# A change to a kernel

A Trainium2 kernel in raw Bass. Each change is traced through the code before it is run; then its result is given, and at the end why.

## The inputs

From the reference program:

~~~python
kernel_name = 'mk_xattn_ffn_d1_seqx_r4_b57ee9'
~~~

The reference program's inputs, by name, type and shape:

~~~text
x: float32 [32, 256, 256]
ctx_1024: float32 [32, 256, 256]
fside_Bx1xSxS2_0: float32 [32, 1, 256, 256]
L0_xattn_Wq: float32 [1024, 256]
L0_xattn_Wk: float32 [1024, 256]
L0_xattn_Wv: float32 [1024, 256]
L0_xattn_Wo: float32 [256, 1024]
L0_ffn_input_ids: int32 [2, 128]
L0_ffn_gate_w: float32 [16, 256]
L0_ffn_gate_b: float32 [16]
L0_ffn_w13: float32 [16, 256, 256]
L0_ffn_w2: float32 [16, 256, 128]
L0_ffn_w13_s: float32 [256, 256]
L0_ffn_w2_s: float32 [256, 128]
~~~

## The kernel

This version passes the check below. Parts that the changes do not touch are left out, as marked.

~~~python
from contextlib import ExitStack
import concourse.bass as bass
from concourse import mybir
F32 = mybir.dt.float32
F32R = mybir.dt.float32r
U32 = mybir.dt.uint32
I32 = mybir.dt.int32
BF16 = mybir.dt.bfloat16
ALU = mybir.AluOpType
ACT = mybir.ActivationFunctionType
AXX = mybir.AxisListType.X
P = 128
EPS = 1e-5
TOPK = 4
ROUTE_SCALE = 2.5
BIG = 3.0e38
DMA = 16
# ... lines 18 to 20 left out
BATCH_TOKENS = 256
# ... lines 22 to 24 left out
GROUP_START = [sum(GROUP_BATCHES[:g]) for g in range(GROUPS + 1)]
EARLY = GROUP_START[-1] - 1
SET_BATCHES = 2
SET_TILES = SET_BATCHES * BATCH_TILES
SETS = GROUP_START[-1] // SET_BATCHES
GROUP_SETS = [n // SET_BATCHES for n in GROUP_BATCHES]
FIRST_SET = [start // SET_BATCHES for start in GROUP_START]
# ... lines 32 to 35 left out
def units_filled(s):
    rows = (s - FIRST_SET[group_of(s)] + 1) * SET_BATCHES * BATCH_TOKENS * TOPK
# ... lines 38 to 47 left out
        self.sem, self.count = sem, 0
# ... lines 49 to 59 left out
    def tile(self, n):
        return self.tiles[n % self.size]
    def sem(self, n):
        return self.sems[n % self.size]
    def wait(self, eng, n):
        eng.wait_ge(self.sem(n), DMA * (n // self.size + 1))
def f32(ap):
    return ap.bitcast(F32)
# ... lines 68 to 71 left out
class Shared:
    def __init__(self, ctx, nc, B, S, D, n_exp):
        def sb(name, shape, dt=F32):
            return ctx.enter_context(nc.sbuf_tensor(name, shape, dt))
        def sem(name):
            return ctx.enter_context(nc.semaphore(name))
        self.ident = sb("ident", [P, P])
# ... lines 79 to 81 left out
        self.rows = Ring(sb, sem, "rows", 5, [P, S // P, D], F32)
# ... lines 83 to 103 left out
        self.raw = [(w[:, 1, 512:512 + D // P * h1], w[:, 0, 512 + D:512 + 2 * D]) for w in spare]
        self.raw += [(block[:, 0:D // P * h1], block[:, D // P * h1:D // P * h1 + D]) for block in self.blocks]
        self.x_third = [nc.alloc_sbuf_tensor_at(f"x_third{n}", [P, D // P, S], F32R, offset=wv_at + 4 * ((2 * n + 1) * ATTENTION_WIDTH + 512))
                        for n in range(2)]
        self.gate_third = nc.alloc_sbuf_tensor_at("gate_third", [P, S // P, EXPERT_WIDTH], F32, offset=wv_at + 4 * (512 + D))
        self.sw13 = [w[:, :, 0:2 * EXPERT_WIDTH + n_exp] for w in self.wv]
        self.hidden_third = [w[:, :, 288:288 + P] for w in self.wv]
# ... lines 111 to 116 stand in the diff
                            for g in range(GROUPS)]
        self.xn_rows = nc.dram_tensor("xn_rows", [EARLY, S, D], F32, kind="Internal").ap()
        self.router = Router(ctx, nc, self)
# ... lines 120 to 139 left out
class Router:
    LEAD = N_EXPERTS // 2
    def __init__(self, ctx, nc, shared):
        def sb(what, shape, dt=F32):
            return ctx.enter_context(nc.sbuf_tensor("r_" + what, shape, dt))
        def sem(what):
            return ctx.enter_context(nc.semaphore("r_" + what))
        self.shared = shared
# ... lines 148 to 158 left out
        self.ends = sb("ends", [P, SETS, N_EXPERTS])
# ... lines 160 to 245 left out
    def place(self, eng, chain, s, k):
        opens = s in FIRST_SET
        rank, count = self.pos[s % 2][:, 0:SET_TILES, :], self.pos[s % 2][:, SET_TILES, :]
        ends, room, following = self.ends[:, s, :], self.room[:, :], self.following[:, :]
# ... lines 250 to 320 left out
    def tabulate(self, dve, g):
        ends = self.ends[:, FIRST_SET[g]:FIRST_SET[g + 1], :].rearrange("p s e -> p (s e)")
# ... lines 323 to 342 left out
    shared.attention_operands = operands
def emit_attention(nc, shared, block, ident_dram, gate_wT, gate_b, iota, x, ctxT, mask, wqT, wkT, wvT, woT, x2, w13_sT, w2_sT, w13T, w2T):
    B, S, D = x.shape
    INNER = wqT.shape[1]
    DH = 64
    H = INNER // DH
    NT = S // P
    NK = D // P
    NP = H // 2
    NE = INNER // P
    G = B * H
    EXP_LAG, T_LAG, PV_LAG, SUM_LAG = 1, 3, 4, 5
# ... lines 355 to 357 left out
    BN_STEPS, AG_STEP, XN_STEPS, XT_STEP = (0, 2), 4, (8, 9), 10
# ... lines 359 to 370 stand in the diff
    PLACED = max(PLACES) + 1
# ... lines 372 to 389 left out
    shared.scattered_before = scattered
# ... lines 391 to 396 left out
    with ExitStack() as ctx:
        def sb(name, shape, dt=F32):
            return ctx.enter_context(nc.sbuf_tensor(name, shape, dt))
        def sem(name):
            return ctx.enter_context(nc.semaphore(name))
        def pair_of(name, shape):
            return sb(name + "_hi", shape, F32R), sb(name + "_lo", shape, F32R)
# ... lines 404 to 406 left out
        wo = pair_of("wo", [P, NE, D])
# ... lines 408 to 423 left out
        ident = shared.ident
        def x_tile(name, shape, dt):
            return {"x_in0": shared.rows.tile(3), "x_in1": shared.rows.tile(4)}.get(name) or sb(name, shape, dt)
        x_in = Ring(x_tile, sem, "x_in", 4, [P, NT, D], F32)
        c_in = Ring(sb, sem, "c_in", 2, [P, NK, S], F32)
# ... lines 429 to 431 left out
        xn = shared.rows.tile(2)
# ... lines 433 to 435 left out
        att = pair_of("att", [P, NE, S])
        att_sum = [sb(f"att_sum{i}", [P, S]) for i in range(2)]
# ... lines 438 to 461 left out
        sv = Ring(sb, sem, "sv", 2, [P, NT, D], F32)
        COPIES = P // (2 * N_EXPERTS)
        gate = sb("gate_parts", [P, NK, COPIES, 2 * N_EXPERTS], F32R)
# ... lines 465 to 468 left out
        veps2, rstd2 = sb("veps2", [P, NT]), sb("rstd2", [P, NT])
# ... lines 470 to 476 stand in the diff
        s_olo, s_small, s_sum = sem("s_olo"), sem("s_small"), sem("s_sum")
# ... lines 478 to 480 left out
        s_pj, s_hi, s_pjfree = sem("s_pj"), sem("s_hi"), sem("s_pjfree")
        s_S, s_T, s_PV = sem("s_S"), sem("s_T"), sem("s_PV")
        s_max, s_exp, s_rinv, s_norm = sem("s_max"), sem("s_exp"), sem("s_rinv"), sem("s_norm")
        s_pthi, s_ptlo, s_atthi, s_attlo = sem("s_pthi"), sem("s_ptlo"), sem("s_atthi"), sem("s_attlo")
        s_bn, s_agg, s_veps, s_rstd, s_xn = sem("s_bn"), sem("s_agg"), sem("s_veps"), sem("s_rstd"), sem("s_xn")
        s_chi, s_clo = sem("s_chi"), sem("s_clo")
        uses, number = {}, {}
        def use(step, what):
            number[what] = len(number)
            uses.setdefault(step, []).append(what)
# ... lines 491 to 512 stand in the diff
            for part, at in enumerate(V_STEPS):
                n, late = divmod(g - at, H)
                if late == 0 and n < B and (n or at >= 0):
                    use(g, ("v", n, part))
                if g == part and at < 0:
                    use(g, ("v", 0, part))
        steps = range(max(uses) + 1)
        def start_up(weight, part):
# ... lines 521 to 523 left out
            part(first[0])
            for i in range(K_HERE[0], Q_HERE[0]):
                weight(i)
            for what in first[1:]:
                part(what)
            for i in range(Q_HERE[0], V_HERE[0]):
# ... lines 530 to 535 stand in the diff
            return slice(a * DH, (a + 1) * DH)
        def stacked_here(eng, pair, a):
            eng.wait_ge(s_qkst[pair % 2][a], 2 * DMA * (pair // 2 + 1))
        shared.banks_read = [(s_pjfree, max(n for n in number.values() if n % 2 == i) + 1) for i in range(2)]
        shared.finished = [(s_pj, len(number)), (shared.s_warm, 1), (router.s_weight, SETS - 1), (s_attlo, G // 2)]
        @block.sync
        def _(sp):
            def load_x(n):
                if n < B:
                    if n >= x_in.size:
                        sp.wait_ge(s_x2out[n % x_in.size], DMA * (n // x_in.size))
                        sp.wait_ge(s_xn2, NT * (min(n - x_in.size, EARLY - 1) + 1))
                    sp.dma_start(x_in.tile(n)[:, :, :], x[n].rearrange("(p t) d -> p t d", p=P)).then_inc(x_in.sem(n), DMA)
# ... lines 549 to 555 left out
            def load_mask(n):
                if n < B:
                    if n >= 2:
                        sp.wait_ge(s_max, H * (n - 1))
# ... lines 560 to 570 left out
            def stack(pair):
                src, to = qk_sp[qk_buf(pair)], qk_st[pair % 2]
                sp.wait_ge(s_pjfree, number[("q", pair)] + 1)
                if pair == 0:
                    sp.wait_ge(s_qkz, 4)
                for a in range(2):
                    if pair >= 2:
                        sp.wait_ge(s_S, 2 * (pair - 2) + a + 1)
                    sp.dma_start(f32(to[half(a), a, :, :]), f32(src[half(a), K_HI:Q_LO, :])).then_inc(s_qkst[pair % 2][a], DMA)
                    sp.dma_start(f32(to[half(1 - a), a, 0:2, :]), f32(src[half(a), K_HI:Q_LO + 1:Q_LO, :])).then_inc(
                        s_qkst[pair % 2][a], DMA)
            def store(b):
                sp.wait_ge(s_pjfree, number[("wo", b, WO_LAST)] + 1)
# ... lines 584 to 612 left out
            sp.wait_ge(s_wlo, ways.index(x_in.tile(1)) + 1)
# ... lines 614 to 619 left out
            for g in steps:
# ... lines 621 to 635 left out
                if g == SHARED_STEP - 6:
                    sp.wait_ge(s_clo, B)
# ... lines 638 to 640 left out
                    sp.wait_ge(s_pj, number[("xT", B - 1)] + 1)
                    sp.dma_start(xn[:, :, :], shared.xn_rows[0].rearrange("(p t) d -> p t d", p=P)).then_inc(shared.s_first_rows[0], DMA)
                    for n in range(2):
                        kept = B - x_in.size + n
                        sp.wait_ge(s_x2out[n], DMA * (kept // x_in.size + 1))
                        sp.wait_ge(s_xn2, NT * (kept + 1))
                        sp.dma_start(x_in.tile(n)[:, :, :], shared.xn_rows[n + 1].rearrange("(p t) d -> p t d", p=P)).then_inc(
                            shared.s_first_rows[n + 1], DMA)
                if g == WEIGHTS_STEP - 4:
                    sp.wait_ge(s_pj, number[("v", B - 1, 2 * NT - 1)] + 1)
                    for n in range(2):
                        shared.load_weights(sp, n, w13T, w2T)
                if 0 <= g - WEIGHTS_STEP < 4:
                    sp.wait_ge(s_pj, number[("q", B * NP - 1)] + 1)
                    for n in range(2 * (g - WEIGHTS_STEP) + 2, 2 * (g - WEIGHTS_STEP) + 4):
                        shared.load_weights(sp, n, w13T, w2T)
# ... lines 657 to 663 stand in the diff
        def _(pool):
            pool.memset(mhalf[:, :], -0.5).then_inc(s_const, 1)
# ... lines 666 to 678 left out
            def split_context(b):
                if b >= 2:
                    pool.wait_ge(s_pj, max(number[("k", b * NP - NP - 1)], number[("v", b - 2, 2 * NT - 1)]) + 1)
                c_in.wait(pool, b)
                pool.tensor_copy(cT[b % 2][0][:, :, :], c_in.tile(b)[:, :, :]).then_inc(s_chi, 1)
            def split_context_low(b):
                hi, lo = cT[b % 2]
                pool.wait_ge(s_chi, b + 1)
                pool.tensor_tensor(lo[:, :, :], c_in.tile(b)[:, :, :], f32(hi[:, :, :]), ALU.subtract).then_inc(s_clo, 1)
            def att_lo(pair):
                pool.wait_ge(s_atthi, pair + 1)
                j = pair % NP
                pool.tensor_tensor(att[1][:, j, :], att_sum[pair % 2][:, :], f32(att[0][:, j, :]), ALU.subtract).then_inc(s_attlo, 1)
# ... lines 692 to 701 left out
            def apply_norm2(b, t):
                if t == 0:
                    pool.wait_ge(s_rstd2, b + 1)
                    if b >= 2:
                        pool.wait_ge(shared.s_xnout[b % 2], DMA * (b // 2))
                        pool.wait_ge(s_pj, number[("rT", b - 2)] + 1)
                pool.tensor_scalar(xn2[b % 2][:, t, :], x_in.tile(b)[:, t, :], mv2[:, t, 0:1], rstd2[:, t:t + 1],
                                   ALU.subtract, ALU.mult).then_inc(s_xn2, 1)
            def scatter(b, t, j):
                g = sum(b >= start for start in GROUP_START[1:GROUPS])
                if t + j == 0:
                    if b % SET_BATCHES == 0:
                        pool.wait_ge(router.s_slot, b // SET_BATCHES + 1)
# ... lines 715 to 722 left out
            for g in range(G):
                b, h = divmod(g, H)
                if wo_weight(g) is not None:
# ... lines 726 to 728 left out
                    pool.tensor_tensor(lo, staged(i), f32(hi), ALU.subtract).then_inc(s_olo, 1)
# ... lines 730 to 738 left out
                if h == CS_STEPS[0] and b + 1 < B:
                    split_context(b + 1)
                if h == CS_STEPS[1] and b + 1 < B:
# ... lines 742 to 750 stand in the diff
                        pool.wait_ge(s_pjfree, number[("rk", s)] + 1)
# ... lines 752 to 758 stand in the diff
            def bank(what):
                n = number[what]
# ... lines 761 to 763 left out
            def fill(what):
# ... lines 765 to 778 left out
                elif kind == "lg":
                    if n == 0:
                        pe.wait_ge(s_gatelo, 1)
                    pe.wait_ge(s_pjfree, number[("rT", n)] + 1)
# ... lines 783 to 786 left out
                elif kind == "lt":
                    pe.wait_ge(s_pjfree, number[("lg", min((n + 1) * SET_BATCHES, EARLY) - 1)] + 1)
# ... lines 789 to 800 left out
                elif kind == "q":
                    b, j = divmod(n, NP)
                    if b == 0 and j % (NP // 2) == 0:
                        pe.wait_ge(s_wlo, Q_HERE[2 * j // NP])
                    pe.wait_ge(s_pjfree, number[("xT", b)] + 1)
# ... lines 806 to 809 left out
                elif kind == "k":
                    b, j = divmod(n, NP)
                    if b == 0 and j % (NP // 2) == 0:
                        pe.wait_ge(s_wlo, K_HERE[2 * j // NP])
# ... lines 814 to 818 left out
                else:
# ... lines 820 to 823 left out
                    for k in range(first, end):
                        pe.wait_ge(s_attlo, n * NP + k + 1)
                        last = split_products(pe, ps[:, 0:D], [a[:, k, t * P:(t + 1) * P] for a in att],
                                              [w[:, k, :] for w in wo], k == first, k == end - 1)
                last.then_inc(s_pj, 1)
            def scores(g):
                pair, a = divmod(g, 2)
                plain, stacked = qk_sp[qk_buf(pair)], qk_st[pair % 2]
                stacked_here(pe, pair, a)
                if g >= 2:
                    pe.wait_ge(s_max, g - 1)
# ... lines 835 to 839 left out
            def transpose_probs(g):
# ... lines 841 to 844 left out
                for t in range(NT):
# ... lines 846 to 851 stand in the diff
                pe.wait_ge(s_ptlo, g + 1)
                if a == 0 and j % (NP // 2) == 0:
                    pe.wait_ge(s_pjfree, number[("v", b, NT - 1 if j == 0 else 2 * NT - 1)] + 1)
                if g >= 2:
                    pe.wait_ge(s_sum, g - 1)
                for k in range(NT):
                    for part in range(2):
                        last = pe.matmul(pV[g % 2][:, 0:S], V[:, k, j, 2 * a:2 * a + 2, :],
                                         PT[g % PT_RING][part][:, k, :], start=k + part == 0, stop=k == NT - 1 and part == 1)
# ... lines 861 to 864 left out
            for g in steps:
# ... lines 866 to 876 stand in the diff
                for what in todo[2:]:
                    fill(what)
        @block.scalar
        def _(act):
            def weight_hi(i):
                act.wait_ge(s_stage[i], DMA)
                act.activation(chunks[i][1][0], staged(i), ACT.Copy).then_inc(s_whi, 1)
            def hi_part(what):
# ... lines 885 to 887 left out
                act.wait_ge(s_pj, number[what] + 1)
                ps = pj[number[what] % 2]
                if kind == "xT":
                    if n >= 2:
                        act.wait_ge(s_pj, number[("q", (n - 1) * NP - 1)] + 1)
                    last = act.activation(xnT[n % 2][0][:, :, :], ps[:, :].rearrange("p (k s) -> p k s", k=NK), ACT.Copy)
                elif kind == "rT":
                    if n:
                        act.wait_ge(s_pj, number[("lg", n - 1)] + 1)
                    last = act.activation(xrT[0][:, :, :], ps[:, :].rearrange("p (k s) -> p k s", k=NK), ACT.Copy)
                elif kind == "v":
                    half_at, t = divmod(what[2], NT)
                    if n and t == 0:
                        act.wait_ge(s_PV, (n - 1) * H + (half_at + 1) * H // 2)
                    j = half_at * NP // 2
                    last = act.activation(V[:, t, j:j + NP // 2, 0:4:3, :],
                                          ps[:, :].rearrange("p (j a d) -> p j a d", a=2, d=DH), ACT.Copy)
                else:
                    if n >= QK_RING:
# ... lines 907 to 912 stand in the diff
                    weight_hi(i)
# ... lines 914 to 916 left out
                if 0 <= n < G:
                    act.wait_ge(s_max, n + 1)
# ... lines 919 to 925 left out
                n = g - SUM_LAG
                if 0 <= n < G:
                    pair, a = divmod(n, 2)
                    act.wait_ge(s_PV, n + 1)
# ... lines 930 to 937 stand in the diff
                    act.wait_ge(s_T, m + 1)
# ... lines 939 to 953 stand in the diff
                                   ACT.Copy).then_inc(s_gatehi, 1)
                if g == SHARED_STEP:
                    act.wait_ge(s_pj, number[("v", B - 1, 2 * NT - 1)] + 1)
                    act.wait_ge(shared.s_sw, 2 * DMA)
                    act.activation(shared.sw13[0][:, :, 0:2 * EXPERT_WIDTH], c_in.tiles[0][:, :, :], ACT.Copy)
                    act.activation(shared.sw13[0][:, :, 2 * EXPERT_WIDTH:], shared.gate[:, :, :], ACT.Copy)
                    act.activation(shared.sw2[0], c_in.tiles[1][:, 0, :], ACT.Copy).then_inc(shared.s_swhi, 1)
                if g in SET_FROM:
                    t = SET_FROM.index(g)
                    act.wait_ge(s_pjfree, number[("lt", t)] + 1)
# ... lines 964 to 966 left out
        def _(dve):
            his = [0]
            def statistics(b, t):
                if t == 0:
                    x_in.wait(dve, b)
                dve.bn_stats(st6[:, t, :], x_in.tile(b)[:, t, :]).then_inc(s_bn, 1)
# ... lines 973 to 977 left out
            def apply_norm(b, t):
                if t == 0:
                    dve.wait_ge(s_rstd, b + 1)
                    if b:
                        dve.wait_ge(s_pj, number[("xT", b - 1)] + 1)
                dve.tensor_scalar(xn[:, t, :], x_in.tile(b)[:, t, :], mv[:, t, 0:1], rstd[:, t:t + 1],
                                  ALU.subtract, ALU.mult).then_inc(s_xn, 1)
            def statistics2(b, t):
                dve.wait_ge(s_pjfree, number[("wo", b, NT + t)] + 1)
                if b and t == 0:
                    dve.wait_ge(s_xn2, NT * b)
                dve.bn_stats(st62[:, t, :], x_in.tile(b)[:, t, :]).then_inc(s_bn2, 1)
# ... lines 990 to 994 left out
            def lo_part(what):
                kind, n = what[0], what[1]
                ps = pj[number[what] % 2]
                if kind == "lg":
                    dve.wait_ge(s_pj, number[what] + 1)
# ... lines 1000 to 1050 left out
            def weight_lo(i):
                hi, lo = chunks[i][1]
                dve.wait_ge(s_whi, i + 1)
                dve.tensor_tensor(lo, staged(i), f32(hi), ALU.subtract).then_inc(s_wlo, 1)
# ... lines 1055 to 1060 left out
            for g in steps:
                b, h = divmod(g, H)
                if 0 <= g < G:
# ... lines 1064 to 1069 left out
                    if g >= E_RING:
                        dve.wait_ge(s_T, g - E_RING + 1)
# ... lines 1072 to 1075 left out
                    last.then_inc(s_max, 1)
                if 0 <= g - EXP_LAG < G:
                    inverse_sums(g - EXP_LAG)
                n = g - SUM_LAG
                if 0 <= n < G:
                    pair, a = divmod(n, 2)
                    dve.wait_ge(s_small, n + 1)
# ... lines 1083 to 1097 stand in the diff
                    if h in BN_STEPS:
                        statistics(b + 1, BN_STEPS.index(h))
# ... lines 1100 to 1117 left out
                if g == SHARED_STEP + 1:
                    dve.wait_ge(shared.s_swhi, 1)
                    for at, source in ((slice(0, 2 * EXPERT_WIDTH), c_in.tiles[0]), (slice(2 * EXPERT_WIDTH, None), shared.gate)):
# ... lines 1121 to 1127 stand in the diff
def count_of(kind, units):
    return sum(u[0] == kind for u in units)
# ... lines 1130 to 1133 left out
def emit_experts(nc, shared, block, x2, w13T, w2T, out):
    B, S, D = x2.shape
    N_EXP = w13T.shape[0]
    INTER = w2T.shape[1]
    NT, NK = S // P, D // P
    H1 = 2 * INTER
    LAST = B - 1
# ... lines 1141 to 1148 left out
    waiting = [b for b in range(B) if b not in PARKED]
    for g in range(GROUPS):
        for k in range(PAIRS_OF[g]):
            units.append(("sorted", g, k))
            while len(waiting) > ENDING and first_c[g] + k + 1 >= sorted_before(waiting[0] // SET_BATCHES) + 4 * (waiting[0] % SET_BATCHES) + 2:
# ... lines 1154 to 1156 left out
    assert count_of("dense", units) == B
    U = len(units)
    at_dense = {u[1]: i for i, u in enumerate(units) if u[0] == "dense"}
    at_sorted = {first_c[u[1]] + u[2]: i for i, u in enumerate(units) if u[0] == "sorted"}
# ... lines 1161 to 1169 stand in the diff
    TABLE_AT = LATE_RANKS[SETS - 1] + LATE_STEPS + 1
    scattered = shared.scattered_before
    BATCH_STEPS, SCATTER_FROM = 4, 10
    scatter_at, fetch_at, at = {}, {}, SCATTER_FROM
    for b in range(scattered, B):
        if b // SET_BATCHES in LATE_RANKS:
# ... lines 1176 to 1195 left out
    PARK, SUM = "park", "sum"
    uses = []
    for b in range(B):
        i, first, last = at_dense[b], gather_of[b * NT], gather_of[b * NT + 1]
# ... lines 1200 to 1227 left out
    def works(i):
        return 0 <= i < U and units[i][0] != "none"
# ... lines 1230 to 1237 left out
    with ExitStack() as ctx:
        def sb(name, shape, dt=F32):
            return ctx.enter_context(nc.sbuf_tensor(name, shape, dt))
        def sem(name):
            return ctx.enter_context(nc.semaphore(name))
        def pair_of(name, shape):
            return sb(name + "_hi", shape, F32R), sb(name + "_lo", shape, F32R)
# ... lines 1245 to 1252 left out
        NLN = len(x_ln)
        READY = len(shared.s_first_rows)
        s_xln = shared.s_first_rows + [sem(f"e_xln{n}") for n in range(READY, NLN)]
# ... lines 1256 to 1266 left out
        acc = [blocks[7 - n // 2 * 4][:, n % 2 * NT * D:(n % 2 + 1) * NT * D].rearrange("p (t d) -> p t d", d=D) for n in range(IN_BLOCKS)]
        KEPT_ROWS = NACC - LATER - 1
        acc += [sb(f"acc{n}", [P, NT, D]) for n in range(IN_BLOCKS, KEPT_ROWS)] + [shared.rows.tile(1)]
        OWN = NACC - LATER - 2
        s_accin, s_accout = [sem(f"e_accin{n}") for n in range(OWN)], [sem(f"e_accout{n}") for n in range(OWN)]
        s_accin[2:2], s_accout[2:2] = [shared.s_gate, shared.s_sw], [shared.s_rows_out[LATER], shared.s_ident]
# ... lines 1273 to 1279 stand in the diff
        NHT = len(hT)
        NYS = 3
        YS_BLOCK = 4
        raw_in = {n: max(e for e in range(N_EXP) if shared.raw_slot(e) == len(shared.wv) + n) for n in range(len(blocks))}
        ys = [blocks[YS_BLOCK + n].rearrange("p (t d) -> p t d", d=D) for n in range(NYS)]
# ... lines 1285 to 1293 left out
        stored = DMA * B // len(shared.s_rows_out)
        loaded_before = [0, 0, 3 * DMA, 2 * DMA] + [0] * (OWN - 2) + [DMA] + [DMA * len(range(scattered + n, LAST, 2)) for n in range(2)]
        stored_before = [0, 0, stored, DMA] + [0] * (OWN - 2) + [stored] * LATER
        assert len(acc) == NACC and LATER_FROM > LATE_AT
        st6, mv = sb("est", [P, NT, 6]), sb("emv", [P, NT, 2])
# ... lines 1299 to 1306 stand in the diff
        s_const = sem("e_const")
# ... lines 1308 to 1314 stand in the diff
        s_rank, s_placed = sem("e_rank"), sem("e_placed")
        s_et = [sem(f"e_et{g}") for g in range(GROUPS)]
        s_cadd, s_chain = sem("e_cadd"), sem("e_chain")
        def hidden_at(i):
            return pR if i - 6 > LATE_RANKS[SET] and turned(i) % 2 else pH
# ... lines 1320 to 1350 left out
        def acc_here(eng, use):
            n = acc_of[use]
            eng.wait_ge(s_accin[n], loaded_before[n] + DMA * (acc_turn[use] + 1))
# ... lines 1354 to 1458 left out
        def _(pool):
# ... lines 1460 to 1473 left out
            def scatter(b, t, j):
# ... lines 1475 to 1484 left out
                rows = xn_last if b == LAST else to_scatter[n % 2]
                pool.indirect_dma_start(
                    out=sorted_rows[g], out_offset=bass.IndirectOffsetOnAxis(ap=shared.slot[:, b * NT + t, j:j + 1], axis=0),
                    in_=rows[:, t, :], in_offset=None).then_inc(shared.s_scat[g][b % 2], DMA)
# ... lines 1489 to 1522 left out
        def _(pe):
            def transposed(i):
                u = units[i]
                if is_last(i):
                    pe.wait_ge(s_norm, NORMED)
                    rows = xn_last
                elif u[0] == "dense":
                    m = before_last.index(u[1])
                    pe.wait_ge(s_xln[m % NLN], DMA * (m // NLN + 1))
                    rows = x_ln[m % NLN]
                else:
                    c = sorted_number(i)
                    q = c // 2
# ... lines 1536 to 1545 stand in the diff
                last.then_inc(s_T, 1)
            experts = {}
            def gate_up(i):
                u, w = units[i], worked(i)
# ... lines 1550 to 1555 stand in the diff
                    for half in range(2):
                        for k in range(NK):
                            last = split_products(pe, pG[w % 2][:, half, :], [w13s[:, k, half * INTER:(half + 1) * INTER] for w13s in sw13],
                                                  [a[:, k, :] for a in xT[w % NXT]], k == 0, k == NK - 1)
# ... lines 1560 to 1595 left out
            def down(i):
# ... lines 1597 to 1610 left out
                        right = [w2e[:, bass.ds(experts[u[1], 2 * u[2] + t], 1), :] for w2e in w2]
                    last = split_products(pe, pY[w % 2][:, t, :], [a[:, t, :] for a in hT[w % NHT]], right, True, True)
# ... lines 1613 to 1619 stand in the diff
                if is_sorted(i - 2):
                    hidden_T(i - 2)
                if works(i - 4):
                    down(i - 4)
                for s, at in LATE_RANKS.items():
# ... lines 1625 to 1627 left out
        def _(act):
            ATTENTION_INPUT_FROM = 6
            def weight_hi(e):
                shared.weights_here(act, e)
                if e == ATTENTION_INPUT_FROM:
                    for n in range(4):
                        act.wait_ge(shared.s_rows_out[n], DMA * (B // 4))
                a = shared.raw_weights(e)[0]
                act.activation(split13(e, 0), a, ACT.Copy).then_inc(s_whi, 1)
            def x_hi(i):
                w = worked(i)
                act.wait_ge(s_T, w + 1)
# ... lines 1640 to 1643 left out
                act.activation(xT[w % NXT][0][:, :, :], pT[w % 2][:, :, :], ACT.Copy).then_inc(s_xhi, 1)
# ... lines 1645 to 1649 left out
            def keep_logits(i):
                w = worked(i)
                act.wait_ge(s_GU, w + 1)
                act.activation(router.sc[SET % 2][:, NT:2 * NT, :], pR[:, 0:NT * N_EXP].rearrange("p (t e) -> p t e", t=NT), ACT.Copy).then_inc(s_lg, 1)
            def hidden_hi(i):
# ... lines 1655 to 1658 left out
                act.activation(hT[w % NHT][0][:, :, :], hidden_source(i), ACT.Copy).then_inc(s_hhi, 1)
            def evict(i):
# ... lines 1661 to 1668 left out
                act.activation(ys[q % NYS][:, quad_tiles(c), :], pY[w % 2][:, :, :], ACT.Copy).then_inc(s_ysp, 1)
# ... lines 1670 to 1674 left out
                last.then_inc(s_norm, 1)
            attention_done(act)
# ... lines 1677 to 1683 stand in the diff
                if works(i):
                    if is_last(i):
                        keep_logits(i)
                    gate_silu(i)
                if works(i - 2):
# ... lines 1689 to 1695 left out
        def _(dve):
# ... lines 1697 to 1701 left out
            def weight_lo(e):
                dve.wait_ge(s_whi, e + 1)
                dve.tensor_tensor(split13(e, 1), shared.raw_weights(e)[0], f32(split13(e, 0)), ALU.subtract).then_inc(s_w13lo, 1)
# ... lines 1705 to 1716 left out
            def x_lo(i):
                w = worked(i)
                dve.wait_ge(s_xhi, w + 1)
# ... lines 1720 to 1722 left out
                dve.tensor_tensor(lo[:, :, :], pT[w % 2][:, :, :], f32(hi[:, :, :]), ALU.subtract).then_inc(s_xlo, 1)
# ... lines 1724 to 1727 left out
            def hidden_lo(i):
# ... lines 1729 to 1731 left out
                dve.tensor_tensor(lo[:, :, :], hidden_source(i), f32(hi[:, :, :]),
                                  ALU.subtract).then_inc(s_hlo, 1)
            def add_shared(i):
                b = units[i][1]
                use = dense_use(b)
# ... lines 1737 to 1741 left out
            def combine(n, part):
                b, t = divmod(n, NT)
                use = use_of[SUM, b]
# ... lines 1745 to 1756 left out
                if t == 0:
                    acc_here(dve, use)
                    dve.wait_ge(router.s_weight, b // SET_BATCHES + 1)
# ... lines 1760 to 1767 left out
            for i in STEPS:
                if is_a("dense", i - 5):
# ... lines 1770 to 1772 left out
                            if gather_of[n] + COMBINE < i:
                                dve.wait_ge(s_cadd, n + 1)
# ... lines 1775 to 1781 stand in the diff
                for e in weights_at.get(i, ()):
                    weight_lo(e)
                if works(i):
                    hidden(i)
                if works(i - 2):
# ... lines 1787 to 1806 left out
def program(nc, ins, out):
    B, S, D = ins["x"].shape
    n_exp = ins["gate_wT"].shape[1]
    x2 = nc.dram_tensor("x_plus_attention", [B, S, D], F32, kind="Internal").ap()
    comb = nc.dram_tensor("combination_weights", [B, n_exp, S], F32, kind="Internal").ap()
    with ExitStack() as ctx:
        shared = Shared(ctx, nc, B, S, D, n_exp)
# ... lines 1814 to 1816 left out
def kernel(**inputs):
# ... lines 1818 to 1835 left out
    ins = {n: nc.dram_tensor(f"in_{n}", a.shape, mybir.dt.from_np(a.dtype), kind="ExternalInput").ap()
# ... lines 1837 to 1841 left out
~~~

## The check

Each version is built for the chip and then run in the instruction-level simulator with its race detector on. The run must end, and the outputs must be finite and agree with the reference within bounds. A version can fail by a data race, a semaphore race, a deadlock, NaN or inf, wrong values, a read of memory that it has not written, or a refusal by the build. The simulator fills memory that was never written with NaN and refuses most reads of bytes that still belong to an earlier tile. The race detector takes semaphore waits and drains, with what follows from them, as order. Queue order serves between TensorE's matmuls and transposes, except in the row-tile case below; on another engine it does not order a compute instruction's write after an earlier compute instruction's read, whatever the distance. It also counts as data races, when nothing orders them, two engines on one PSUM bank and 32-partition quadrant, reads included; two matmuls from different row tiles of one tiling mode into one bank and quadrant; and two Pool instructions in which different Q7 cores both read or both write the same 16 partitions, the cores being counted from each operand's start partition. A wait on an engine's compute instruction covers its earlier compute instructions. Most reads of SBUF or PSUM bytes last written under another tensor's name are refused, padding included.

## Change 1, to the kernel above

~~~diff
--- before.py
+++ after.py
@@ -111,6 +111,9 @@
         self.sw2 = [w[:, 0, 512:512 + D] for w in self.wv]
         self.s_sw, self.s_swhi, self.s_swlo = (sem(n) for n in ("s_sw", "s_swhi", "s_swlo"))
         self.s_first_rows = [sem(f"s_first_rows{n}") for n in range(3)]
+        self.x_first = [sb("x_first" + part, [P, D // P, S], F32R) for part in ("_hi", "_lo")]
+        self.banks = [ctx.enter_context(nc.psum_tensor(f"pS{i}", [P, S // P, S], F32)) for i in range(2)]
+        self.s_turned, self.s_xhi, self.s_xlo = (sem(n) for n in ("s_turned", "s_xhi", "s_xlo"))
         self.s_rows_out = [sem(f"s_rows_out{i}") for i in range(4)]
         self.s_zero = [sem(f"s_zero{n}") for n in range(2)]
         self.sorted_rows = [nc.dram_tensor(f"sorted_rows{g}", [2 * PAIRS_OF[g] * P, D], F32, kind="Internal").ap()
@@ -359,12 +362,14 @@
     V_STEPS = (12 - H, 13 - H, 4, 5)
     WO_STEPS = (15, H + 1, H + 7, H + 9)
     BN2_STEPS, AG2_STEP, XN2_STEPS, XN_OUT_STEP, RT_STEP, LG_STEP, LT_STEP = (10, 11), 12, (13, 15), 4, 3, 6, 8
-    END_STEPS = 2
+    WO_END, RT_END, LG_END, LT_END = (15, H + 1, H + 4, H + 6), 4, 5, 7
+    TURN_AT, SPLIT_AT = {G: 0, G + 4: 1}, (G + 2, G + 3)
     router = shared.router
     SET_FROM = [(SET_BATCHES * s + SET_BATCHES + 1) * H + LT_STEP + 1 for s in range(SETS - 1)]
     RANK_STEP = 11
     RANKS_AT = [(SET_BATCHES * s + SET_BATCHES + 2) * H + RANK_STEP for s in range(EARLY_SETS)]
     CHOICE_AT = {10: (0,), 11: (1,), 13: (2, 3), 14: (4,), 15: (5, 6), 17: (7, 8), 19: (11,), 21: (9,), 22: (10,), 23: (12, 13), 24: (14, 15)}
+    LAST_CHOICE_AT = {10: (0,), 11: (1,), 18: (2, 3), 19: (4, 5), 20: (6, 7, 8), 21: (9,), 22: (10, 11), 23: (12, 13, 14, 15)}
     def choice_start(s):
         return (SET_BATCHES * s + SET_BATCHES + 1) * H
     PLACES = {3: 2, 5: 2, 6: 3, 7: 2, 8: 1, 11: 2, 12: 3, 13: 2, 14: 3, 15: 2, 16: 1}
@@ -470,7 +475,7 @@
         s_bn2, s_agg2, s_veps2, s_rstd2, s_xn2 = (sem(n) for n in ("s_bn2", "s_agg2", "s_veps2", "s_rstd2", "s_xn2"))
         s_gatehi, s_gatelo, s_iota, s_ones = (sem(n) for n in ("s_gatehi", "s_gatelo", "s_iota", "s_ones"))
         pj = [ctx.enter_context(nc.psum_tensor(f"pj{i}", [P, 512], F32)) for i in range(2)]
-        pS = [ctx.enter_context(nc.psum_tensor(f"pS{i}", [P, NT, S], F32)) for i in range(2)]
+        pS = shared.banks
         pT = [ctx.enter_context(nc.psum_tensor(f"pT{i}", [P, NT, S], F32)) for i in range(2)]
         pV = [ctx.enter_context(nc.psum_tensor(f"pV{i}", [P, 512], F32)) for i in range(2)]
         s_whi, s_wlo = sem("s_whi"), sem("s_wlo")
@@ -491,22 +496,24 @@
         FIRST = -1
         for what in [("xT", 0)] + [(kind, pair) for kind in "kq" for pair in range(QK_LEAD)]:
             use(FIRST, what)
-        for g in range(G - H + WO_STEPS[-1] + 1):
+        for g in range(G + LT_END + 1):
             b, h = divmod(g, H)
             if g < G and g // 2 + QK_LEAD < G // 2:
                 use(g, ("kq"[g % 2], g // 2 + QK_LEAD))
+            if 0 <= b - 2 < EARLY and h == (RT_END if b - 2 == EARLY - 1 else RT_STEP):
+                use(g, ("rT", b - 2))
             for part, at in enumerate(WO_STEPS):
                 n, late = divmod(g - at, H)
-                if late == 0 and 0 <= n < B:
+                if late == 0 and 0 <= n < B - 1:
                     use(g, ("wo", n, part))
+                if g == (B - 1) * H + WO_END[part]:
+                    use(g, ("wo", B - 1, part))
             if h == XT_STEP and b + 1 < B:
                 use(g, ("xT", b + 1))
-            if h == RT_STEP and 0 <= b - 2 < EARLY:
-                use(g, ("rT", b - 2))
             ends = b - 2 == EARLY - 1
-            if 0 <= b - 2 < EARLY and h == LG_STEP - (END_STEPS if ends else 0):
+            if 0 <= b - 2 < EARLY and h == (LG_END if ends else LG_STEP):
                 use(g, ("lg", b - 2))
-            if 0 <= b - 2 < EARLY and h == LT_STEP - (END_STEPS - 1 if ends else 0) and ((b - 2) % SET_BATCHES == SET_BATCHES - 1 or ends):
+            if 0 <= b - 2 < EARLY and h == (LT_END if ends else LT_STEP) and ((b - 2) % SET_BATCHES == SET_BATCHES - 1 or ends):
                 use(g, ("lt", (b - 2) // SET_BATCHES))
             if g in RANKS_AT:
                 use(g, ("rk", RANKS_AT.index(g)))
@@ -530,6 +537,8 @@
                 weight(i)
         WO_LAST = 2 * NT - 1
         assert len(V_STEPS) == 2 * NT == len(WO_STEPS)
+        def ahead(g):
+            return 1 if g < G - 1 else 0
         def qk_buf(pair):
             return pair % QK_RING
         def half(a):
@@ -657,7 +666,7 @@
                 if h == CM_STEP:
                     load_context(b + 1)
                     load_mask(b + 1)
-                if h == WO_STEPS[-1] - H and b:
+                if b and (h == WO_STEPS[-1] - H if b < B else g == steps[-1]):
                     store(b - 1)
                     load_x(b + 2)
         @block.gpsimd
@@ -742,9 +751,9 @@
                     split_context_low(b + 1)
                 if h == AG_STEP and b + 1 < B:
                     inverse_std(b + 1)
-                if h == AG2_STEP and 0 <= b - 1 < EARLY:
+                if h == (AG2_STEP if b - 1 < EARLY - 1 else H - 1) and 0 <= b - 1 < EARLY:
                     inverse_std2(b - 1)
-                if h in XN2_STEPS and 0 <= b - 1 < EARLY:
+                if h in XN2_STEPS and 0 <= b - 1 < EARLY - 1:
                     apply_norm2(b - 1, XN2_STEPS.index(h))
                 for s, k in place_at.get(g, ()):
                     if k == 0:
@@ -752,7 +761,9 @@
                     router.place(pool, router.placing, s, k)
                 if g in scatter_at:
                     scatter(*scatter_at[g])
-            for pair in range((G - SUM_LAG) // 2, G // 2):
+            for n, pair in enumerate(range((G - SUM_LAG) // 2, G // 2)):
+                if n < NT:
+                    apply_norm2(EARLY - 1, n)
                 att_lo(pair)
         @block.tensor
         def _(pe):
@@ -846,6 +857,14 @@
                     for k in range(NT):
                         last = pe.transpose(pT[g % 2][:, k, t * P:(t + 1) * P], e[:, t, k * P:(k + 1) * P], ident[:, :])
                 last.then_inc(s_T, 1)
+            def turn_rows(n):
+                rows = (xn, x_in.tile(0))[n]
+                pe.wait_ge(shared.s_first_rows[n], DMA)
+                pe.wait_ge(s_max, G - 1 + n)
+                for t in range(NT):
+                    for k in range(NK):
+                        last = pe.transpose(pS[n][:, k, t * P:(t + 1) * P], rows[:, t, k * P:(k + 1) * P], ident[:, :])
+                last.then_inc(shared.s_turned, 1)
             def values(g):
                 pair, a = divmod(g, 2)
                 b, j = divmod(pair, NP)
@@ -866,11 +885,14 @@
                 if 0 <= g < G:
                     scores(g)
                 todo = uses.get(g, ())
-                for what in todo[:1]:
+                early = ahead(g)
+                for what in todo[:early]:
                     fill(what)
                 if 0 <= g - T_LAG < G:
                     transpose_probs(g - T_LAG)
-                for what in todo[1:2]:
+                if g in TURN_AT:
+                    turn_rows(TURN_AT[g])
+                for what in todo[early:2]:
                     fill(what)
                 if 0 <= g - PV_LAG < G:
                     values(g - PV_LAG)
@@ -907,6 +929,13 @@
                         act.wait_ge(s_S, 2 * (n - QK_RING + 1))
                     last = act.activation(qk_sp[qk_buf(n)][:, K_HI if kind == "k" else Q_HI, :], ps[:, 0:S], ACT.Copy)
                 last.then_inc(s_hi, 1)
+            def attention_hi(n):
+                pair = n // 2
+                b, j = divmod(pair, NP)
+                act.wait_ge(s_sum, n + 1)
+                if b and j % (NP // 2) == 0:
+                    act.wait_ge(s_pj, number[("wo", b - 1, NT - 1 if j == 0 else WO_LAST)] + 1)
+                act.activation(att[0][:, j, :], att_sum[pair % 2][:, :], ACT.Copy).then_inc(s_atthi, 1)
             start_up(weight_hi, hi_part)
             for g in steps:
                 for i in later_weights(g):
@@ -930,8 +959,11 @@
                     if pair >= 2:
                         act.wait_ge(s_attlo, pair - 1)
                     act.activation(att_sum[pair % 2][half(a), :], pV[n % 2][half(1 - a), 0:S], ACT.Copy).then_inc(s_small, 1)
+                if g >= G and 0 <= n < G and n % 2:
+                    attention_hi(n)
                 todo = uses.get(g, ())
-                for what in todo[:1]:
+                early = ahead(g)
+                for what in todo[:early]:
                     hi_part(what)
                 m = g - T_LAG
                 if 0 <= m < G:
@@ -939,15 +971,13 @@
                     if m >= PT_RING:
                         act.wait_ge(s_PV, m - PT_RING + 1)
                     act.activation(PT[m % PT_RING][0][:, :, :], pT[m % 2][:, :, :], ACT.Copy).then_inc(s_pthi, 1)
-                for what in todo[1:]:
+                for what in todo[early:]:
                     hi_part(what)
-                if 0 <= n < G and n % 2:
-                    pair = n // 2
-                    b, j = divmod(pair, NP)
-                    act.wait_ge(s_sum, n + 1)
-                    if b and j % (NP // 2) == 0:
-                        act.wait_ge(s_pj, number[("wo", b - 1, NT - 1 if j == 0 else WO_LAST)] + 1)
-                    act.activation(att[0][:, j, :], att_sum[pair % 2][:, :], ACT.Copy).then_inc(s_atthi, 1)
+                if 0 <= n < G and n % 2 and g < G:
+                    attention_hi(n)
+                if g == SPLIT_AT[0]:
+                    act.wait_ge(shared.s_turned, 1)
+                    act.activation(shared.x_first[0][:, :, :], pS[0][:, :, :], ACT.Copy).then_inc(shared.s_xhi, 1)
                 if g == H:
                     act.wait_ge(shared.s_gate, 3 * DMA)
                     act.activation(gate[:, :, :, 0:N_EXPERTS], shared.gate[:, :, :].unsqueeze(2).broadcast_to([P, NK, COPIES, N_EXPERTS]),
@@ -1083,15 +1113,20 @@
                     dve.tensor_tensor(att_sum[pair % 2][half(a), :], pV[n % 2][half(a), 0:S],
                                       att_sum[pair % 2][half(a), :], ALU.add).then_inc(s_sum, 1)
                 todo = uses.get(g, ())
-                for what in todo[:1]:
+                early = ahead(g)
+                for what in todo[:early]:
                     lo_part(what)
                 if 0 <= g - T_LAG < G:
                     n = g - T_LAG
                     dve.wait_ge(s_pthi, n + 1)
                     hi, lo = PT[n % PT_RING]
                     dve.tensor_tensor(lo[:, :, :], pT[n % 2][:, :, :], f32(hi[:, :, :]), ALU.subtract).then_inc(s_ptlo, 1)
-                for what in todo[1:]:
+                for what in todo[early:]:
                     lo_part(what)
+                if g == SPLIT_AT[1]:
+                    dve.wait_ge(shared.s_xhi, 1)
+                    dve.tensor_tensor(shared.x_first[1][:, :, :], pS[0][:, :, :], f32(shared.x_first[0][:, :, :]), ALU.subtract).then_inc(
+                        shared.s_xlo, 1)
                 for i in later_weights(g):
                     weight_lo(i)
                 if 0 <= g < G and b + 1 < B:
@@ -1121,7 +1156,7 @@
                         dve.tensor_tensor(shared.sw13[1][:, :, at], source[:, :, :], f32(shared.sw13[0][:, :, at]), ALU.subtract)
                     dve.tensor_tensor(shared.sw2[1], c_in.tiles[1][:, 0, :], f32(shared.sw2[0]), ALU.subtract).then_inc(shared.s_swlo, 1)
                 for t in range(SETS - 1):
-                    for k in CHOICE_AT.get(g - choice_start(t), ()):
+                    for k in (CHOICE_AT if t < SETS - 2 else LAST_CHOICE_AT).get(g - choice_start(t), ()):
                         router.choose(dve, t, k)
                 if g == TABLE_AT:
                     router.tabulate(dve, 0)
@@ -1161,9 +1196,10 @@
     in_turn = [u[1] for u in units if u[0] == "dense"]
     turn_of = {b: m for m, b in enumerate(in_turn)}
     before_last = [b for b in in_turn if b != LAST]
+    TURNED_BEFORE, SPLIT_BEFORE = 2, 1
     SPLIT_STEPS = 12
     CHOOSE_AT = SPLIT_STEPS - 1
-    LATE_RANKS = {SETS - 2: 0, SETS - 1: CHOOSE_AT + 9}
+    LATE_RANKS = {SETS - 2: 1, SETS - 1: CHOOSE_AT + 9}
     LATE_PLACES, POOL_PLACES = 3, 2
     LATE_STEPS = -(-router.PLACE_STEPS // LATE_PLACES)
     POOL_STEPS = -(-router.PLACE_STEPS // POOL_PLACES)
@@ -1273,7 +1309,7 @@
         NXG = 3
         xg = [sb(f"xg{n}", [P, QUAD_TILES, D]) for n in range(NXG)]
         s_xg = [sem(f"e_xg{n}") for n in range(NXG)]
-        xT = [pair_of(f"exT{n}", [P, NK, S]) for n in range(2)] + [shared.x_third]
+        xT = [shared.x_first, pair_of("exT1", [P, NK, S]), shared.x_third]
         gate_act = [sb(f"gate_act{n}", [P, NT, INTER]) for n in range(2)] + [shared.gate_third]
         NXT, NGA = len(xT), len(gate_act)
         hT = [pair_of(f"ehT{n}", [P, NT, P]) for n in range(2)] + [shared.hidden_third]
@@ -1299,8 +1335,8 @@
         veps, rstd, nmr = (sb(f"e{what}", [P, NT]) for what in ("veps", "rstd", "nmr"))
         mhalf = sb("emhalf", [P, NT])
         expert_of = sb("expert_of", [1, 2 * first_c[-1]], I32)
-        pT = [ctx.enter_context(nc.psum_tensor(f"epT{n}", [P, NK, S], F32)) for n in range(2)]
         pG = [ctx.enter_context(nc.psum_tensor(f"epG{n}", [P, NT, H1], F32)) for n in range(2)]
+        pT = shared.banks
         pH = ctx.enter_context(nc.psum_tensor("epH", [P, 512], F32))
         pY = [ctx.enter_context(nc.psum_tensor(f"epY{n}", [P, NT, D], F32)) for n in range(2)]
         pR = ctx.enter_context(nc.psum_tensor("epR", [P, 512], F32))
@@ -1308,7 +1344,7 @@
         s_whi, s_w2hi, s_w13lo, s_w2lo = sem("e_whi"), sem("e_w2hi"), sem("e_w13lo"), sem("e_w2lo")
         s_norm = sem("e_norm")
         VARIANCE, INVERSE, SHIFT, NORMED = 1, 2, 3, 4
-        s_T, s_xhi, s_xlo = sem("e_T"), sem("e_xhi"), sem("e_xlo")
+        s_T, s_xhi, s_xlo = shared.s_turned, shared.s_xhi, shared.s_xlo
         s_GU, s_act, s_lg, s_hid = sem("e_GU"), sem("e_act"), sem("e_lg"), sem("e_hid")
         s_hT, s_hhi, s_hlo = sem("e_hT"), sem("e_hhi"), sem("e_hlo")
         s_y, s_ysp, s_yde = sem("e_y"), sem("e_ysp"), sem("e_yde")
@@ -1536,10 +1572,7 @@
                     pe.wait_ge(s_xg[q % NXG], DMA * (q // NXG + 1))
                     rows = xg[q % NXG][:, quad_tiles(c), :]
                 w = worked(i)
-                if w >= 2:
-                    pe.wait_ge(s_xlo, w - 1)
-                else:
-                    pe.wait_ge(*shared.banks_read[w])
+                pe.wait_ge(s_xlo, w - 1)
                 for t in range(NT):
                     for k in range(NK):
                         last = pe.transpose(pT[w % 2][:, k, t * P:(t + 1) * P], rows[:, t, k * P:(k + 1) * P], shared.ident[:, :])
@@ -1550,6 +1583,8 @@
                 pe.wait_ge(s_xlo, w + 1)
                 if w >= 2:
                     pe.wait_ge(s_hid, w - 1)
+                else:
+                    pe.wait_ge(*shared.banks_read[w])
                 if u[0] == "dense":
                     if i == 0:
                         pe.wait_ge(shared.s_swlo, 1)
@@ -1613,7 +1648,7 @@
                 last.then_inc(s_y, 1)
             attention_done(pe)
             for i in STEPS:
-                if works(i + 2):
+                if works(i + 2) and i + 2 >= TURNED_BEFORE:
                     transposed(i + 2)
                 if works(i):
                     gate_up(i)
@@ -1677,7 +1712,7 @@
             for i in STEPS:
                 if is_a("sorted", i - 5):
                     evict(i - 5)
-                if works(i + 2):
+                if works(i + 2) and i + 2 >= SPLIT_BEFORE:
                     x_hi(i + 2)
                 for e in weights_at.get(i, ()):
                     weight_hi(e)
@@ -1775,7 +1810,7 @@
                     add_shared(i - 5)
                 if is_last(i + 4):
                     shift()
-                if works(i + 2):
+                if works(i + 2) and i + 2 >= SPLIT_BEFORE:
                     x_lo(i + 2)
                 for n in gather_at.get(i - COMBINE, ()):
                     combine(n, 0)
~~~

### Trace

1. The hunks in order.
 - Shared: adds `x_first_hi/lo`, moves the two `pS` banks there, and adds `s_turned`, `s_xhi`, `s_xlo`.
 - Schedule: `WO_END`, `RT_END`, `LG_END`, `LT_END`, `TURN_AT`, `SPLIT_AT`, `LAST_CHOICE_AT`.
 - Attention PSUM: `pS = shared.banks`.
 - Uses: run to G+7; rT is listed before wo.
 - `ahead(g)`: 0 from g=G-1.
 - SP: the last store sits at `steps[-1]`.
 - Pool: last `inverse_std2` at H-1; last `apply_norm2` pair after the loop.
 - PE: `turn_rows`, and the reordered fills.
 - ACT: `attention_hi`, a split at G+2.
 - DVE: a split at G+3, and the choice table.
 - Experts: `LATE_RANKS` 0 to 1; `xT[0]` becomes `x_first`; `pG` is allocated first; `pT` is the shared banks; three semaphores are aliased; the `banks_read` wait moves to `gate_up`; guards skip the first turns and split.

2. Sizes. `[P,512]` viewed as (k s) with S=256 gives NK=2, D=256, NT=2. Steps such as `WO_STEPS[0]=15` and `12-H` fit H=16, so G=16B. `kept = B - x_in.size + n` occupying tile n means B is a multiple of 4. EARLY=B-1.

3. PSUM. Attention: pS 2, pj 2, pT 2, pV 2, at 2 KiB each: 8 banks. Experts: shared 2, epG 2, epH 1, epY 2, epR 1: 8 banks. With `pS` now outermost, epG0/1 fall where pj0/1 were. Does anything order the last pj reads before the new matmuls? `gate_up` for w=0,1 does `pe.wait_ge(*shared.banks_read[w])`, the last `s_pjfree` of that parity. epH and epY stay over old pT/pV banks, as before. The order holds.

4. SBUF. `x_first` is 2 x 2 KiB for the whole program, and experts drop exT0, 4 KiB. Attention grows by 4 KiB; its other tiles are left out, so the total cannot be formed.

5. End schedule by hand. wo(B-1) parts: (B-1)·16+15=G-1, then G+1, G+4, G+6. rT(B-2) at G+4, lg at G+5, lt at G+7. Steps therefore end at G+7, formerly G+9. Is work at G+8 lost? `choice_start(SETS-2)` is (B-1)·16=G-16; the old table's key 24 would be G+8, but `LAST_CHOICE_AT` ends at 23, that is G+7, and lists 0 to 15 each once. `g - SUM_LAG` ends at G+4. SP's h==9 would be G+9, replaced by `g == steps[-1]`. `SET_FROM` last is G-7. These fit. `SHARED_STEP`, `WEIGHTS_STEP` and `TABLE_AT` in attention have left-out values.

6. Choice order. Formerly 11 preceded 9; now it runs 9, 10, 11. The body of `choose` is left out, so whether 11 may follow 10 cannot be read; ascending order is the plainer one.

7. `turn_rows(0)` at g=G writes pS[0]. Its last reader was the maximum of g=G-2, whose count is G-1: `pe.wait_ge(s_max, G - 1 + n)` gives G-1. For n=1 at G+4 the wait is G, covering g=G-1 on pS[1]. `scores` relies on the same semaphore for reuse (`s_max, g - 1`). Rows: `s_first_rows[0]` at 16 covers `xn_rows[0]` into `xn`; `[1]` covers `xn_rows[1]` into `x_in.tile(0)`, the same tensors and names. Transposing F32 SBUF into F32 PSUM, 128 columns a block, is legal.

8. Splits. ACT at G+2 waits `s_turned` 1, then reads pS[0] and writes `x_first[0]`. DVE at G+3 waits `s_xhi` 1, reads pS[0] and `x_first[0]`, and writes `x_first[1]`. ACT and DVE are thus ordered on the bank. The next writer of pS[0] is w=2, which waits `s_xlo` ≥ 1. DVE has one PSUM input and one SBUF input, as it should.

9. Counts carry over. `s_T` reaches 2 from the two turns, `s_xhi` and `s_xlo` reach 1. In experts `TURNED_BEFORE=2` starts transposes at unit 2 with waits w-1=1; `SPLIT_BEFORE=1` starts x_hi at w=1, wait 2. Each semaphore has one incrementing engine. This needs units 0 and 1 to be dense batches 0 and 1; the three preloaded rows and the `i == 0` dense wait agree, the unit-list start being left out.

10. Deadlock at the end? Pool after its loop: pairs from (G-5)//2=G/2-3, three of them: norm t=0, att_lo(G/2-3), norm t=1, att_lo(G/2-2), att_lo(G/2-1). att_lo(G/2-3) needs `attention_hi(G-5)` at ACT step G, needing values(G-5) at PE step G-1: ahead of all turns. PE's rT at G+4 needs the norm t=1, which follows only that. ACT at G+2 runs `attention_hi(G-3)` before pthi(G-1); it needs values(G-3) from PE G+1 and the DVE sum at the head of DVE G+2; neither needs pthi(G-1). PE's wo2 at G+4 needs all G/2 att_lo; ACT G+4 runs `attention_hi(G-1)` before `hi_part(rT)`, needing values(G-1) at PE G+3. SP's xn2 store at G+4 needs only the norms. No cycle appears.

11. Moved norm. `apply_norm2(B-2)` reads `x_in.tile(2)`; the end reload replaces only tiles 0 and 1, with kept at most B-3 and a wait of 2(B-2), met before the last norm. `inverse_std2` at H-1 still precedes, and the norm waits `s_rstd2`. mv2 is not rewritten afterward, as the last statistics batch is EARLY-1.

12. Lost cover. Previously x_hi(0/1) followed PE transposes that waited on `banks_read`. Now `s_T`=2 can come from step G+4, before attention ends; ACT then writes exT1 over attention memory. Is DVE's `lo_part(wo3)` at G+6 still running there? `attention_done(act)` precedes the loop, and `shared.finished` holds `s_pj` at its total, `s_attlo` at G/2 and `s_weight` at SETS-1. The last set's choice now ends at DVE G+7, after the G+6 and G+7 `lo_part` calls, so a DVE increment there covers them. The increment line is left out. SP's last store of x_in is guarded for e=6 by `s_rows_out`; whether the 4 KiB shift moves another expert tile under it cannot be formed.

13. `xT` names: `[shared.x_first, pair_of("exT1"...), shared.x_third]`; `x_first` is written and read under one name. `gate_up(0)` waits `s_xlo` ≥ 1. Closed.

14. Weighing. No fault follows from the printed lines. The riskiest new access is `turn_rows` into the score banks with later reuse by experts; `s_max` at G-1+n and `s_xlo` at w-1 close it. Remaining doubt is attention space, the choice order and the shifted overlap of tiles. The forecast is that the version passes.

Verdict before the run: it passes the check (chance of passing: 72 in 100).

### Result

The version passed the check. It also gave the right result on a Trainium2 chip.

## Why change 1 passed

A near version read memory that it had not written, or went out of bounds:

~~~text
RuntimeError: Attempt to read data for psum tensor epT1 (id: 12) accessed memory that's potentially conflicting with
  - pS1 (line 477, 
~~~

From that version to this one:

~~~diff
--- before.py
+++ after.py
@@ -113,4 +113,5 @@
         self.s_first_rows = [sem(f"s_first_rows{n}") for n in range(3)]
         self.x_first = [sb("x_first" + part, [P, D // P, S], F32R) for part in ("_hi", "_lo")]
+        self.banks = [ctx.enter_context(nc.psum_tensor(f"pS{i}", [P, S // P, S], F32)) for i in range(2)]
         self.s_turned, self.s_xhi, self.s_xlo = (sem(n) for n in ("s_turned", "s_xhi", "s_xlo"))
         self.s_rows_out = [sem(f"s_rows_out{i}") for i in range(4)]
@@ -475,5 +476,5 @@
         s_gatehi, s_gatelo, s_iota, s_ones = (sem(n) for n in ("s_gatehi", "s_gatelo", "s_iota", "s_ones"))
         pj = [ctx.enter_context(nc.psum_tensor(f"pj{i}", [P, 512], F32)) for i in range(2)]
-        pS = [ctx.enter_context(nc.psum_tensor(f"pS{i}", [P, NT, S], F32)) for i in range(2)]
+        pS = shared.banks
         pT = [ctx.enter_context(nc.psum_tensor(f"pT{i}", [P, NT, S], F32)) for i in range(2)]
         pV = [ctx.enter_context(nc.psum_tensor(f"pV{i}", [P, 512], F32)) for i in range(2)]
@@ -1336,5 +1337,5 @@
         expert_of = sb("expert_of", [1, 2 * first_c[-1]], I32)
         pG = [ctx.enter_context(nc.psum_tensor(f"epG{n}", [P, NT, H1], F32)) for n in range(2)]
-        pT = [ctx.enter_context(nc.psum_tensor(f"epT{n}", [P, NK, S], F32)) for n in range(2)]
+        pT = shared.banks
         pH = ctx.enter_context(nc.psum_tensor("epH", [P, 512], F32))
         pY = [ctx.enter_context(nc.psum_tensor(f"epY{n}", [P, NT, D], F32)) for n in range(2)]
~~~

The most fragile point is the second turned row set. `turn_rows(1)` writes `pS[1]` during attention at `TURN_AT` G+4, but attention splits only `pS[0]`. The read of the second bank comes in the expert phase: the guard `i + 2 >= SPLIT_BEFORE` lets `x_hi` run for w=1 and copy `pT[1]`, although the guard `TURNED_BEFORE` means no expert transpose wrote it.

`self.banks` allocates the pair once, and `pS = shared.banks` with `pT = shared.banks` makes writer and reader use one tensor, alive through both phases. The near version gave the expert side its own `epT{n}`; its message names exactly `epT1` against `pS1`. The rule comes from the check: most reads of bytes last written under another tensor's name are refused. `epT0` is spared this, since unit 0's split reads `pS[0]` inside attention.

By allocation order, old `pj`, `pS` and `epG`, `epT` would give `epT1` the same bank as `pS1`, so the near fault is likely one of naming only; its chip behaviour is not run.

Order is kept by `pe.wait_ge(s_max, G - 1 + n)` before the turn, by `s_T` at w + 1 before `x_hi`, and by `pe.wait_ge(s_xlo, w - 1)` before reuse. With the pair allocated first, `epG` likely lands on the `pj` banks, and the moved `banks_read` wait in `gate_up` guards that.

The trace in hindsight. Steps 3, 7, 8 and 9 carry the forecast: bank reuse, the `s_max` counts G-1 and G, and the carried counts `s_T` 2, `s_xhi` 1, `s_xlo` 1. The one gap is the point that broke the near version. Step 13 checks names only for `x_first`, and no step follows `pS[1]` to its expert read under `pT[1]`, though step 3 does note that the banks are shared.

The passing run settles, for the check, the open doubts on attention space (step 4), the choice order 9, 10, 11 (step 6), the shifted tiles (step 12) and the assumed first units (step 9). Steps 4, 6, 9 and 12 rested partly on left-out lines. The chip run was reported separately and also gave the right result.

To carry over. When work is moved across a phase boundary so that one phase writes a PSUM bank and the next reads it, check that both sides use the same tensor, not merely the same bank, and that the waits for the bank's old and new users moved with it.
